# GpSimd block that builds the unpacking matrix for the two-stage packed binary convolution

A Trainium2 kernel in raw Bass, reviewed for correctness before it was run.

## The reference

~~~python
import numpy as np
import jax
import jax.numpy as jnp
def _softmax(x, axis=-1):
    return jax.nn.softmax(x, axis=axis)
def _gelu(x):
    return jax.nn.gelu(x, approximate=True)
def _silu(x):
    return jax.nn.silu(x)
def _sigmoid(x):
    return jax.nn.sigmoid(x)
def _layernorm(x, axis=-1, eps=1e-5):
    m = jnp.mean(x, axis=axis, keepdims=True)
    v = jnp.var(x, axis=axis, keepdims=True)
    return (x - m) / jnp.sqrt(v + eps)
def _scatter_add(tgt, idx, src, axis=0):
    return tgt.at[idx].add(src)
def _segment_sum(src, seg, n):
    return jax.ops.segment_sum(src, seg, n)
kernel_name = 'mk_conv_seq_d1_conv_nchw256_86b073'
def setup_inputs(seed: int = 0):
    np.random.seed(seed)
    _w = jnp.asarray
    def _rec_inputs():
        import jax
        import jax.numpy as jnp
        _gk = jax.random.key(seed)
        x = -0.0002091 + 1 * jax.random.normal(jax.random.fold_in(_gk, 1), (32, 256, 56, 56), jnp.float32)
        return x
    x = _rec_inputs()
    def _L0_conv_setup():
        import jax, jax.numpy as jnp
        import numpy as np
        EPS = 1e-05
        @jax.custom_vjp
        def binarize(x):
            return jnp.where(x >= 0, 1.0, -1.0).astype(x.dtype)
        def _bin_fwd(x):
            return (binarize(x), x)
        def _bin_bwd(x, g):
            return (g * (jnp.abs(x) <= 1.0).astype(g.dtype),)
        binarize.defvjp(_bin_fwd, _bin_bwd)
        def bconv3x3(x, w, stride=1):
            bx = binarize(x)
            bw = binarize(w)
            return jax.lax.conv_general_dilated(bx, bw, window_strides=(stride, stride), padding=[(1, 1), (1, 1)], dimension_numbers=('NCHW', 'OIHW', 'NCHW'))
        def bn(x, gamma, beta, mean, var):
            inv = gamma / jnp.sqrt(var + EPS)
            return x * inv[None, :, None, None] + (beta - mean * inv)[None, :, None, None]
        def channel_shuffle(x, groups=2):
            b, c, h, w = x.shape
            x = x.reshape(b, groups, c // groups, h, w)
            x = jnp.transpose(x, (0, 2, 1, 3, 4))
            return x.reshape(b, c, h, w)
        def hardtanh(x):
            return jnp.clip(x, -1.0, 1.0)
        key = jax.random.key(seed)
        ks = jax.random.split(key, 13)
        P = 128
        inp = {'x': jax.random.normal(ks[0], (32, 2 * P, 56, 56), jnp.float32), 'w1': jax.random.normal(ks[1], (P, P, 3, 3), jnp.float32) * 0.05, 'w2': jax.random.normal(ks[2], (P, P, 3, 3), jnp.float32) * 0.05, 'bn1_gamma': jax.random.uniform(ks[3], (P,), jnp.float32, 0.5, 1.5), 'bn1_beta': jax.random.normal(ks[4], (P,), jnp.float32) * 0.1, 'bn1_mean': jax.random.normal(ks[5], (P,), jnp.float32), 'bn1_var': jax.random.uniform(ks[6], (P,), jnp.float32, 0.5, 1.5), 'bn2_gamma': jax.random.uniform(ks[7], (P,), jnp.float32, 0.5, 1.5), 'bn2_beta': jax.random.normal(ks[8], (P,), jnp.float32) * 0.1, 'bn2_mean': jax.random.normal(ks[9], (P,), jnp.float32), 'bn2_var': jax.random.uniform(ks[10], (P,), jnp.float32, 0.5, 1.5), 'move0_bias': jax.random.normal(ks[11], (P,), jnp.float32) * 0.01, 'move1_bias': jax.random.normal(ks[12], (P,), jnp.float32) * 0.01}
        return inp
    _L0_conv_all = _L0_conv_setup()
    _L0_conv_in = {k: v for k, v in _L0_conv_all.items() if k in ('w1', 'w2', 'bn1_gamma', 'bn1_beta', 'bn1_mean', 'bn1_var', 'bn2_gamma', 'bn2_beta', 'bn2_mean', 'bn2_var', 'move0_bias', 'move1_bias', )}
    del _L0_conv_all
    return {
        "x": x,
        "L0_conv_w1": _L0_conv_in["w1"],
        "L0_conv_w2": _L0_conv_in["w2"],
        "L0_conv_bn1_gamma": _L0_conv_in["bn1_gamma"],
        "L0_conv_bn1_beta": _L0_conv_in["bn1_beta"],
        "L0_conv_bn1_mean": _L0_conv_in["bn1_mean"],
        "L0_conv_bn1_var": _L0_conv_in["bn1_var"],
        "L0_conv_bn2_gamma": _L0_conv_in["bn2_gamma"],
        "L0_conv_bn2_beta": _L0_conv_in["bn2_beta"],
        "L0_conv_bn2_mean": _L0_conv_in["bn2_mean"],
        "L0_conv_bn2_var": _L0_conv_in["bn2_var"],
        "L0_conv_move0_bias": _L0_conv_in["move0_bias"],
        "L0_conv_move1_bias": _L0_conv_in["move1_bias"],
    }
def reference(x, L0_conv_w1, L0_conv_w2, L0_conv_bn1_gamma, L0_conv_bn1_beta, L0_conv_bn1_mean, L0_conv_bn1_var, L0_conv_bn2_gamma, L0_conv_bn2_beta, L0_conv_bn2_mean, L0_conv_bn2_var, L0_conv_move0_bias, L0_conv_move1_bias):
    import jax
    import jax.numpy as jnp
    def _L0_conv_ref(x, w1, w2, bn1_gamma, bn1_beta, bn1_mean, bn1_var, bn2_gamma, bn2_beta, bn2_mean, bn2_var, move0_bias, move1_bias):
        import jax, jax.numpy as jnp
        import numpy as np
        EPS = 1e-05
        @jax.custom_vjp
        def binarize(x):
            return jnp.where(x >= 0, 1.0, -1.0).astype(x.dtype)
        def _bin_fwd(x):
            return (binarize(x), x)
        def _bin_bwd(x, g):
            return (g * (jnp.abs(x) <= 1.0).astype(g.dtype),)
        binarize.defvjp(_bin_fwd, _bin_bwd)
        def bconv3x3(x, w, stride=1):
            bx = binarize(x)
            bw = binarize(w)
            return jax.lax.conv_general_dilated(bx, bw, window_strides=(stride, stride), padding=[(1, 1), (1, 1)], dimension_numbers=('NCHW', 'OIHW', 'NCHW'))
        def bn(x, gamma, beta, mean, var):
            inv = gamma / jnp.sqrt(var + EPS)
            return x * inv[None, :, None, None] + (beta - mean * inv)[None, :, None, None]
        def channel_shuffle(x, groups=2):
            b, c, h, w = x.shape
            x = x.reshape(b, groups, c // groups, h, w)
            x = jnp.transpose(x, (0, 2, 1, 3, 4))
            return x.reshape(b, c, h, w)
        def hardtanh(x):
            return jnp.clip(x, -1.0, 1.0)
        P = w1.shape[0]
        x_act, x_idle = (x[:, :P], x[:, P:])
        residual = x_act
        out = bn(bconv3x3(x_act, w1, stride=1), bn1_gamma, bn1_beta, bn1_mean, bn1_var)
        out = hardtanh(out + residual)
        x_idle = x_idle + move0_bias[None, :, None, None]
        out = channel_shuffle(jnp.concatenate([out, x_idle], axis=1))
        x_act2, x_idle2 = (out[:, :P], out[:, P:])
        residual = x_act2
        out = bn(bconv3x3(x_act2, w2, stride=1), bn2_gamma, bn2_beta, bn2_mean, bn2_var)
        out = hardtanh(out + residual)
        x_idle2 = x_idle2 + move1_bias[None, :, None, None]
        out = channel_shuffle(jnp.concatenate([out, x_idle2], axis=1))
        return out
    def _gn(v, G=32, eps=1e-5):
        B_, C_, H_, W_ = v.shape
        g = v.reshape(B_, G, C_ // G, H_, W_)
        m = jnp.mean(g, axis=(2, 3, 4), keepdims=True)
        s = jnp.var(g, axis=(2, 3, 4), keepdims=True)
        return ((g - m) / jnp.sqrt(s + eps)).reshape(v.shape)
    def _ln_c(v, eps=1e-6):
        m = jnp.mean(v, axis=1, keepdims=True)
        s = jnp.var(v, axis=1, keepdims=True)
        return (v - m) / jnp.sqrt(s + eps)
    def _ln_t(v, eps=1e-5):
        m = jnp.mean(v, axis=-1, keepdims=True)
        s = jnp.var(v, axis=-1, keepdims=True)
        return (v - m) / jnp.sqrt(s + eps)
    def _to_tokens(v):
        B_, C_, H_, W_ = v.shape
        return v.reshape(B_, C_, H_ * W_).transpose(0, 2, 1)
    def _from_tokens(t, like):
        B_, C_, H_, W_ = like.shape
        return t.transpose(0, 2, 1).reshape(B_, C_, H_, W_)
    x = _L0_conv_ref(x, L0_conv_w1, L0_conv_w2, L0_conv_bn1_gamma, L0_conv_bn1_beta, L0_conv_bn1_mean, L0_conv_bn1_var, L0_conv_bn2_gamma, L0_conv_bn2_beta, L0_conv_bn2_mean, L0_conv_bn2_var, L0_conv_move0_bias, L0_conv_move1_bias)
    return x
_drawn_inputs = setup_inputs
def setup_inputs(seed=0):
    import zlib
    import numpy as np
    out = dict(_drawn_inputs(seed))
    spreads = {}
    factors = {'L0_conv_bn2_beta': 4.816, 'L0_conv_bn2_var': 2.829, 'L0_conv_move1_bias': 8.0}
    for name, (base, spread) in spreads.items():
        noise = np.random.default_rng([zlib.crc32(name.encode()), seed]).standard_normal(out[name].shape)
        drawn = base * np.exp(spread * noise) if base else spread * noise
        out[name] = jnp.asarray(drawn.astype(out[name].dtype))
    for name, factor in factors.items():
        out[name] = (out[name] * factor).astype(out[name].dtype)
    return out
~~~

## The kernel before

This version deadlocked:

~~~text
DeadlockException: Deadlock detected!
simulate(): machine quiescent with 10 timeline(s) still parked — deadlock:
  core 0 I-1087: parked on SemWait { wait: SyncWait { sync_type: semaphore, id: 107, ant_name: Some("s_unpack"), wait_mode: sem_ge_imm, wait_value: Some(1), wait_reg: None }, receive_overhead_ns: 12 }
  core 0 I-1450: parked on SemWait { wait: SyncWait { sync_type: semaphore, id: 145, ant_name: Some("conv_ready1"), wait_mode: sem_ge_imm, wait_value: Some(1), wait_reg: None }, receive_overhead_ns: 8 }
  core 0 I-1452: parked on DeviceAcquire { device: Engine { engine: Activation, component: WAIT_STAGE }, role: OTHER, parts: DeviceParts { mask: 65535, mode: 0 } }
  core 0 I-1454: parked on DeviceAcquire { device: Engine { engine: Activation, component: WAIT_STAGE }, role: OTHER, parts: DeviceParts { mask: 65535, mode: 0 } }
  core 0 I-1795: parked on SemWait { wait: SyncWait { sync_type: semaphore, id: 96, ant_name: Some("barrier_Pool_Activation_PE_DVE_SP_gather"), wait_mode: sem_ge_imm, wait_value: Some(4), wait_reg: None }, receive_overhead_ns: 8 }
  core 0 I-591: parked on SemWait { wait: SyncWait { sync_type: semaphore, id: 145, ant_name: Some("conv_ready1"), wait_mode: sem_ge_imm, wait_value: Some(1), wait_reg: None }, receive_overhead_ns: 7 }
  core 0 I-593: parked on DeviceAcquire { device: Engine { engine: DVE, component: WAIT_STAGE }, role: OTHER, parts: DeviceParts { mask: 65535, mode: 0 } }
[cut]
~~~

~~~python
import concourse.bass as bass
from concourse import mybir
from contextlib import ExitStack
IMAGES = 32
P = 128
HALF = P // 2
SIDE = 56
PIX = SIDE * SIDE
TAPS = 9
EPS = 1e-5
RADIX = 2047.0
ROUNDER = 1.5 * 2.0 ** 23
HROWS = SIDE // 2
VROWS = HROWS + 2
PITCH = SIDE + 2
CHUNK_ROWS = 7
CHUNKS = HROWS // CHUNK_ROWS
CHUNK = CHUNK_ROWS * SIDE
BANK = 512
HPIX = HROWS * SIDE
MAIN_SLOTS = 8
SIDE_SLOTS = 4
STEPS = IMAGES + 3
AHEAD = 4
GAMMA, BETA, MEAN, VAR, MOVE0, MOVE1 = 0, 2, 4, 6, 8, 9
def steps(fori, unroll, head, turns):
    for c in range(head):
        yield 0, c
    with fori(0, turns) as it:
        for c in range(head, head + unroll):
            yield it, c
    for c in range(head, STEPS - unroll * turns):
        yield turns, c
def image(it, c, unroll=MAIN_SLOTS):
    if isinstance(it, int) and not 0 <= unroll * it + c < IMAGES:
        return None
    return it * unroll + c
def main_slot(it, c):
    return c % MAIN_SLOTS, it + c // MAIN_SLOTS
def side_slot(it, c):
    return c % SIDE_SLOTS, it * (MAIN_SLOTS // SIDE_SLOTS) + c // SIDE_SLOTS
def binary_block(nc, x, w1, w2, params, out):
    fp32, fp16 = mybir.dt.float32, mybir.dt.float16
    ALU, ACT = mybir.AluOpType, mybir.ActivationFunctionType
    ctx = ExitStack()
    with ctx:
        def sb(name, shape, dt):
            return ctx.enter_context(nc.sbuf_tensor(name, shape, dt))
        def sem(name):
            return ctx.enter_context(nc.semaphore(name))
        main = [sb(f"main{s}", [P, PIX], fp32) for s in range(MAIN_SLOTS)]
        side = [sb(f"side{s}", [P, PIX], fp32) for s in range(SIDE_SLOTS)]
        upper = [sb(f"upper{k}", [P, VROWS * SIDE], fp16) for k in (1, 2)]
        lower = [sb(f"lower{k}", [P, VROWS * SIDE], fp16) for k in (1, 2)]
        packed = [sb(f"packed{k}", [P, 2 + VROWS * PITCH + 2], fp16) for k in (1, 2)]
        rounded = [sb(f"rounded{k}", [P, HPIX], fp32) for k in (1, 2)]
        low_conv = [sb(f"low_conv{k}", [P, HPIX], fp16) for k in (1, 2)]
        signs = [sb(f"signs{k}", [P, TAPS * P], fp16) for k in (1, 2)]
        unpack = sb("unpack", [P, P], fp16)
        par = sb("par", [P, 10], fp32)
        t = sb("t", [P, 32], fp32)
        conv = [ctx.enter_context(nc.psum_tensor(f"conv{k}", [P, CHUNKS * BANK], fp32)) for k in (1, 2)]
        raw_w = [main[MAIN_SLOTS - 1][:, k * TAPS * P:(k + 1) * TAPS * P] for k in (0, 1)]
        sv, ss, sr, sq, inv = (t[:, 2 * k:2 * k + 2] for k in range(5))
        bias, gain, low, high = (t[:, 2 * k:2 * k + 2] for k in range(5, 9))
        shift = t[:, 18:19]
        thresh = t[:, 19:20]
        side_add = t[:, 20:21]
        mean_inv = t[:, 22:24]
        clip_bias = t[:, 24:26]
        s_par = sem("s_par")
        s_w = sem("s_w")
        s_var = sem("s_var")
        s_sqrt = sem("s_sqrt")
        s_chain = sem("s_chain")
        s_params = sem("s_params")
        s_unpack0 = sem("s_unpack0")
        s_unpack = sem("s_unpack")
        s_signs = sem("s_signs")
        act_in = [sem(f"act_in{s}") for s in range(MAIN_SLOTS)]
        mix_in = [sem(f"mix_in{s}") for s in range(MAIN_SLOTS)]
        main_out = [sem(f"main_out{s}") for s in range(MAIN_SLOTS)]
        side_in = [sem(f"side_in{s}") for s in range(SIDE_SLOTS)]
        side_out = [sem(f"side_out{s}") for s in range(SIDE_SLOTS)]
        halves_ready = [sem(f"halves_ready{k}") for k in (1, 2)]
        packed_ready = [sem(f"packed_ready{k}") for k in (1, 2)]
        conv_ready = [sem(f"conv_ready{k}") for k in (1, 2)]
        rounded_ready = [sem(f"rounded_ready{k}") for k in (1, 2)]
        low_ready = [sem(f"low_ready{k}") for k in (1, 2)]
        up_ready = [sem(f"up_ready{k}") for k in (1, 2)]
        low_summed = [sem(f"low_summed{k}") for k in (1, 2)]
        up_summed = [sem(f"up_summed{k}") for k in (1, 2)]
        clipped = [sem(f"clipped{k}") for k in (1, 2)]
        moved = sem("moved")
        side_added = sem("side_added")
        out_final = sem("out_final")
        def rows(tile, first, count, pitch=SIDE):
            return tile[:, first * pitch:(first + count) * pitch]
        def bank_view(k):
            return conv[k][:, :].rearrange("p (c n) -> p c n", n=BANK)[:, :, 0:CHUNK]
        def chunk_view(ap):
            return ap.rearrange("p (c n) -> p c n", n=CHUNK)
        block = ctx.enter_context(nc.Block())
        @block.sync
        def _(sp):
            sp.dma_start(par[:, :], params).then_inc(s_par, 16)
            def channels(n, first, count):
                return x[bass.ds(n, 1), first:first + count, :].rearrange("a p n -> (a p) n")
            def load_act(it, c, reused=True):
                slot, turn = main_slot(it, c)
                if reused:
                    sp.wait_ge(main_out[slot], turn * 32)
                sp.dma_start(main[slot][:, :], channels(image(it, c), 0, P)).then_inc(act_in[slot], 16)
            def load_side(it, c, reused=True):
                slot, turn = side_slot(it, c)
                if reused:
                    sp.wait_ge(side_out[slot], turn * 32)
                sp.dma_start(side[slot][0:HALF, :], channels(image(it, c), P + HALF, HALF)).then_inc(side_in[slot], 16)
            def load_mix(it, c):
                slot, turn = main_slot(it, c)
                sp.wait_ge(moved, image(it, c) + 1)
                sp.dma_start(main[slot][HALF:P, :], channels(image(it, c), P, HALF)).then_inc(mix_in[slot], 16)
            def store(n, tile, first, channel, done):
                dst = out[bass.ds(n, 1), :, channel, :].rearrange("a j n -> (a j) n")
                sp.dma_start(dst, tile[first:first + HALF, :]).then_inc(done, 16)
            load_act(0, 0, reused=False)
            for k, w in enumerate((w1, w2)):
                sp.dma_start(raw_w[k], w).then_inc(s_w, 16)
            load_act(0, 1, reused=False)
            load_side(0, 0, reused=False)
            for c in range(2, AHEAD):
                load_act(0, c, reused=False)
            for it, c in steps(sp.Fori, MAIN_SLOTS, head=4, turns=3):
                peeled = isinstance(it, int) and it == 0
                if image(it, c + AHEAD) is not None:
                    if peeled and c + AHEAD == MAIN_SLOTS - 1:
                        sp.wait_ge(s_signs, 1)
                    load_act(it, c + AHEAD, reused=not peeled or c + AHEAD >= MAIN_SLOTS)
                if image(it, c + 1) is not None:
                    load_side(it, c + 1, reused=not peeled or c + 1 >= SIDE_SLOTS)
                n = image(it, c - 1)
                if n is not None:
                    load_mix(it, c - 1)
                    slot = side_slot(it, c - 1)[0]
                    store(n, side[slot], HALF, 1, side_out[slot])
                    sp.wait_ge(side_added, n + 1)
                    store(n, side[slot], 0, 3, side_out[slot])
                n = image(it, c - 3)
                if n is not None:
                    slot = main_slot(it, c - 3)[0]
                    sp.wait_ge(out_final, n + 1)
                    store(n, main[slot], HALF, 2, main_out[slot])
                    store(n, main[slot], 0, 0, main_out[slot])
            for s in range(SIDE_SLOTS):
                sp.wait_ge(side_out[s], 32 * (IMAGES // SIDE_SLOTS))
            for s in range(MAIN_SLOTS):
                sp.wait_ge(main_out[s], 32 * (IMAGES // MAIN_SLOTS))
        @block.vector
        def _(dve):
            links = [0]
            def link(ins):
                links[0] += 1
                ins.then_inc(s_chain, 1)
                dve.wait_ge(s_chain, links[0])
            def pack(k, src, thr, n, reused=True):
                if reused:
                    dve.wait_ge(packed_ready[k], n)
                nc.vector.tensor_scalar(rows(upper[k], 1, HROWS + 1), rows(src, 0, HROWS + 1), thr, (RADIX + 1) / 2,
                                        ALU.is_ge, ALU.subtract)
                nc.vector.tensor_scalar(rows(lower[k], 0, HROWS + 1), rows(src, HROWS - 1, HROWS + 1), thr, RADIX,
                                        ALU.is_ge, ALU.mult).then_inc(halves_ready[k], 1)
                dve.wait_ge(halves_ready[k], n + 1)
                if reused:
                    dve.wait_ge(conv_ready[k], n)
                inner = packed[k][:, 2:2 + VROWS * PITCH].rearrange("p (r c) -> p r c", c=PITCH)[:, :, 0:SIDE]
                nc.vector.tensor_tensor(inner, upper[k][:, :].rearrange("p (r c) -> p r c", c=SIDE),
                                        lower[k][:, :].rearrange("p (r c) -> p r c", c=SIDE),
                                        ALU.add).then_inc(packed_ready[k], 1)
            def sum_low(k, tile, n):
                dve.wait_ge(low_ready[k], n + 1)
                nc.vector.scalar_tensor_tensor(out=rows(tile, HROWS, HROWS), in0=low_conv[k][:, :],
                                               scalar=gain[:, k:k + 1], in1=rows(tile, HROWS, HROWS),
                                               op0=ALU.mult, op1=ALU.add).then_inc(low_summed[k], 1)
            def sum_up(k, tile, n):
                dve.wait_ge(up_ready[k], n + 1)
                x_up = chunk_view(rows(tile, 0, HROWS))
                nc.vector.scalar_tensor_tensor(out=x_up, in0=bank_view(k), scalar=gain[:, k:k + 1], in1=x_up,
                                               op0=ALU.mult, op1=ALU.add).then_inc(up_summed[k], 1)
            def clip(k, tile, n):
                dve.wait_ge(low_summed[k], n + 1)
                dve.wait_ge(up_summed[k], n + 1)
                nc.vector.tensor_scalar(tile[:, :], tile[:, :], high[:, k:k + 1], low[:, k:k + 1],
                                        ALU.min, ALU.max).then_inc(clipped[k], 1)
            for k in (0, 1):
                nc.vector.memset(rows(upper[k], 0, 1), -RADIX / 2)
                nc.vector.memset(rows(lower[k], VROWS - 1, 1), RADIX / 2)
                ins = nc.vector.memset(packed[k][:, :], 0.0)
            link(ins)
            dve.wait_ge(s_par, 16)
            nc.vector.tensor_scalar(sv, par[:, VAR:VAR + 2], EPS, None, ALU.add).then_inc(s_var, 1)
            dve.wait_ge(act_in[0], 16)
            pack(0, main[0], 0.0, 0, reused=False)
            dve.wait_ge(s_w, 32)
            for k in (0, 1):
                link(nc.vector.tensor_scalar(signs[k][:, :], raw_w[k], 0.0, 2.0, ALU.is_ge, ALU.mult))
                ins = nc.vector.tensor_scalar(signs[k][:, :], signs[k][:, :], 1.0, None, ALU.subtract)
            ins.then_inc(s_signs, 1)
            dve.wait_ge(s_sqrt, 1)
            link(nc.vector.reciprocal(sr, ss))
            link(nc.vector.tensor_tensor(sq, sv, sr, ALU.mult))
            link(nc.vector.tensor_tensor(sr, ss, sq, ALU.add))
            link(nc.vector.tensor_scalar(sq, sr, 0.5, None, ALU.mult))
            link(nc.vector.reciprocal(sr, sq))
            link(nc.vector.tensor_tensor(inv, par[:, GAMMA:GAMMA + 2], sr, ALU.mult))
            link(nc.vector.tensor_tensor(mean_inv, par[:, MEAN:MEAN + 2], inv, ALU.mult))
            link(nc.vector.tensor_tensor(bias, par[:, BETA:BETA + 2], mean_inv, ALU.subtract))
            link(nc.vector.tensor_scalar(gain, inv, 2.0, None, ALU.mult))
            link(nc.vector.tensor_copy(shift[0:HALF, :], bias[0:HALF, 0:1]))
            link(nc.vector.tensor_copy(shift[HALF:P, :], par[HALF:P, MOVE0:MOVE0 + 1]))
            link(nc.vector.tensor_scalar(thresh, shift, -1.0, None, ALU.mult))
            link(nc.vector.tensor_copy(clip_bias[:, 0:1], bias[:, 0:1]))
            link(nc.vector.tensor_tensor(clip_bias[:, 1:2], bias[:, 1:2], shift, ALU.add))
            link(nc.vector.tensor_scalar(low, clip_bias, -1.0, -1.0, ALU.mult, ALU.add))
            link(nc.vector.tensor_scalar(high, clip_bias, -1.0, 1.0, ALU.mult, ALU.add))
            link(nc.vector.tensor_tensor(side_add[0:HALF, :], par[0:HALF, MOVE0:MOVE0 + 1],
                                         par[0:HALF, MOVE1:MOVE1 + 1], ALU.add))
            nc.vector.tensor_tensor(side_add[HALF:P, :], bias[HALF:P, 0:1], par[HALF:P, MOVE1:MOVE1 + 1],
                                    ALU.add).then_inc(s_params, 1)
            dve.wait_ge(s_params, 1)
            for it, c in steps(dve.Fori, MAIN_SLOTS, head=4, turns=3):
                now, before, last, ahead = (image(it, c + d) for d in (0, -2, -3, 1))
                if last is not None:
                    tile = main[main_slot(it, c - 3)[0]]
                    sum_low(1, tile, last)
                    sum_up(1, tile, last)
                if before is not None:
                    slot, turn = main_slot(it, c - 2)
                    dve.wait_ge(mix_in[slot], turn * 16 + 16)
                    dve.wait_ge(clipped[0], before + 1)
                    pack(1, main[slot], thresh, before, reused=last is not None)
                if last is not None:
                    clip(1, tile, last)
                if ahead is not None:
                    slot, turn = main_slot(it, c + 1)
                    dve.wait_ge(act_in[slot], turn * 16 + 16)
                    pack(0, main[slot], 0.0, ahead)
                if now is not None:
                    tile = main[main_slot(it, c)[0]]
                    sum_low(0, tile, now)
                    sum_up(0, tile, now)
                    clip(0, tile, now)
        @block.tensor
        def _(pe):
            def taps(k, first, count):
                for tap in range(first, first + count):
                    kh, kw = divmod(tap, 3)
                    for chunk in range(CHUNKS):
                        at = 2 + (chunk * CHUNK_ROWS + kh) * PITCH + kw - 1
                        window = packed[k][:, at:at + CHUNK_ROWS * PITCH].rearrange("p (r c) -> p r c", c=PITCH)
                        ins = nc.tensor.matmul(conv[k][:, chunk * BANK:chunk * BANK + CHUNK],
                                               signs[k][:, tap * P:(tap + 1) * P], window[:, :, 0:SIDE],
                                               start=(tap == 0), stop=(tap == TAPS - 1))
                return ins
            def take_off(k, n):
                pe.wait_ge(low_ready[k], n + 1)
                for chunk in range(CHUNKS):
                    ins = nc.tensor.matmul(conv[k][:, chunk * BANK:chunk * BANK + CHUNK], unpack[:, :],
                                           low_conv[k][:, chunk * CHUNK:(chunk + 1) * CHUNK],
                                           start=False, stop=True, skip_group_check=True)
                ins.then_inc(up_ready[k], 1)
            pe.wait_ge(s_signs, 1)
            pe.wait_ge(s_unpack, 1)
            for it, c in steps(pe.Fori, 1, head=3, turns=IMAGES - 3):
                now, before, last = (image(it, c - d, 1) for d in (0, 2, 3))
                if now is not None:
                    pe.wait_ge(packed_ready[0], now + 1)
                    if not isinstance(now, int) or now > 0:
                        pe.wait_ge(up_summed[0], now)
                    taps(0, 0, 5)
                if last is not None:
                    take_off(1, last)
                if now is not None:
                    taps(0, 5, TAPS - 5).then_inc(conv_ready[0], 1)
                if before is not None:
                    pe.wait_ge(packed_ready[1], before + 1)
                    if last is not None:
                        pe.wait_ge(up_summed[1], before)
                    taps(1, 0, 4)
                if now is not None:
                    take_off(0, now)
                if before is not None:
                    taps(1, 4, TAPS - 4).then_inc(conv_ready[1], 1)
        @block.scalar
        def _(act_engine):
            act_engine.wait_ge(s_var, 1)
            nc.scalar.activation(ss, sv, ACT.Sqrt).then_inc(s_sqrt, 1)
            act_engine.wait_ge(s_params, 1)
            def round_low(k, n):
                act_engine.wait_ge(conv_ready[k], n + 1)
                nc.scalar.activation(chunk_view(rounded[k][:, :]), bank_view(k), ACT.Copy, bias=ROUNDER,
                                     scale=1.0 / RADIX).then_inc(rounded_ready[k], 1)
            def narrow_low(k, n, reused):
                act_engine.wait_ge(rounded_ready[k], n + 1)
                if reused:
                    act_engine.wait_ge(low_summed[k], n)
                    act_engine.wait_ge(up_ready[k], n)
                nc.scalar.activation(low_conv[k][:, :], rounded[k][:, :], ACT.Copy, bias=-ROUNDER,
                                     scale=1.0).then_inc(low_ready[k], 1)
            for it, c in steps(act_engine.Fori, MAIN_SLOTS, head=4, turns=3):
                now, leaving, before, last = (image(it, c - d) for d in (0, 1, 2, 3))
                if leaving is not None:
                    slot, turn = side_slot(it, c - 1)
                    tile = main[main_slot(it, c - 1)[0]]
                    act_engine.wait_ge(side_in[slot], turn * 16 + 16)
                    act_engine.wait_ge(clipped[0], leaving + 1)
                    nc.scalar.activation(side[slot][HALF:P, :], tile[HALF:P, :], ACT.Identity,
                                         bias=side_add[HALF:P, :]).then_inc(moved, 1)
                if now is not None:
                    round_low(0, now)
                    narrow_low(0, now, reused=not isinstance(now, int) or now > 0)
                if leaving is not None:
                    nc.scalar.activation(side[slot][0:HALF, :], side[slot][0:HALF, :], ACT.Identity,
                                         bias=side_add[0:HALF, :]).then_inc(side_added, 1)
                if last is not None:
                    tile = main[main_slot(it, c - 3)[0]]
                    act_engine.wait_ge(clipped[1], last + 1)
                    nc.scalar.activation(tile[:, :], tile[:, :], ACT.Identity,
                                         bias=clip_bias[:, 1:2]).then_inc(out_final, 1)
                if before is not None:
                    round_low(1, before)
                    narrow_low(1, before, reused=last is not None)
def kernel(x, L0_conv_w1, L0_conv_w2, L0_conv_bn1_gamma, L0_conv_bn1_beta, L0_conv_bn1_mean, L0_conv_bn1_var,
           L0_conv_bn2_gamma, L0_conv_bn2_beta, L0_conv_bn2_mean, L0_conv_bn2_var, L0_conv_move0_bias,
           L0_conv_move1_bias):
    import numpy as np
    import concourse.bacc as bacc
    from concourse.bass_utils import run_bass_kernel_spmd
    even, odd = np.arange(0, P, 2), np.arange(1, P, 2)
    order = np.concatenate([even, odd])
    a = [np.asarray(v) for v in (L0_conv_bn1_gamma, L0_conv_bn2_gamma, L0_conv_bn1_beta, L0_conv_bn2_beta,
                                 L0_conv_bn1_mean, L0_conv_bn2_mean, L0_conv_bn1_var, L0_conv_bn2_var)]
    for k in (1, 3, 5, 7):
        a[k] = a[k][order]
    move0, move1 = np.asarray(L0_conv_move0_bias), np.asarray(L0_conv_move1_bias)
    a += [np.concatenate([move0[HALF:], move0[:HALF]]), move1[np.concatenate([odd, even])]]
    arrays = {
        "x": np.ascontiguousarray(np.asarray(x)).reshape(IMAGES, 2 * P, PIX),
        "w1": np.ascontiguousarray(np.asarray(L0_conv_w1).transpose(1, 2, 3, 0)).reshape(P, TAPS * P),
        "w2": np.ascontiguousarray(np.asarray(L0_conv_w2)[order][:, order].transpose(1, 2, 3, 0)).reshape(P, TAPS * P),
        "params": np.ascontiguousarray(np.stack(a, axis=1)),
    }
    nc = bacc.Bacc("TRN2", target_bir_lowering=False, num_devices=1)
    aps = {n: nc.dram_tensor(n, v.shape, mybir.dt.float32, kind="ExternalInput").ap() for n, v in arrays.items()}
    out = nc.dram_tensor("out", (IMAGES, HALF, 4, PIX), mybir.dt.float32, kind="ExternalOutput").ap()
    binary_block(nc, aps["x"], aps["w1"], aps["w2"], aps["params"], out)
    r = run_bass_kernel_spmd(nc, [arrays], core_ids=[0])
    return r.results[0]["out"].reshape(IMAGES, 2 * P, SIDE, SIDE)
~~~

## The change

The kernel runs two binarized 3x3 convolutions per image. It packs the upper and lower half image into one fp16 operand as `upper + 2047*lower`, so a single pass of matmuls serves both halves. The lower sum is recovered by scaling and rounding, and it is then subtracted from PSUM by a matmul with `unpack`, a diagonal of -2047. The change adds a GpSimd block that zeroes `unpack`, puts `-RADIX` on the diagonal with `affine_select`, and signals `s_unpack`, for which the TensorEngine waits before its first matmul.

~~~diff
--- before.py
+++ after.py
@@ -328,8 +328,14 @@
                                          bias=clip_bias[:, 1:2]).then_inc(out_final, 1)
                 if before is not None:
                     round_low(1, before)
                     narrow_low(1, before, reused=last is not None)
+        @block.gpsimd
+        def _(pool):
+            nc.gpsimd.memset(unpack[:, :], 0.0).then_inc(s_unpack0, 1)
+            pool.wait_ge(s_unpack0, 1)
+            nc.gpsimd.affine_select(out=unpack[:, :], in_=unpack[:, :], compare_op=ALU.not_equal, fill=-RADIX,
+                                    base=0, pattern=[[-1, P]], channel_multiplier=1).then_inc(s_unpack, 1)
 def kernel(x, L0_conv_w1, L0_conv_w2, L0_conv_bn1_gamma, L0_conv_bn1_beta, L0_conv_bn1_mean, L0_conv_bn1_var,
            L0_conv_bn2_gamma, L0_conv_bn2_beta, L0_conv_bn2_mean, L0_conv_bn2_var, L0_conv_move0_bias,
            L0_conv_move1_bias):
     import numpy as np
~~~

## The check

The check is the build for the chip, then a run in the instruction-level simulator with its race detector on. The run must end, and the outputs must be finite and agree with the reference within bounds. The ways it can end:

A. it passes
B. a data race: two accesses to the same memory (SBUF, PSUM or DRAM) that nothing orders, a PSUM bank conflict among them
C. a semaphore race: a wait that different increments can meet, or an increment or clear that is not ordered with a wait and can change what the wait sees
D. deadlock or hang: instructions wait on each other for ever, whether the build finds the cycle, the simulator stops, or the run times out
E. NaN or inf turns up in an output or on the way
F. wrong values: finite, but they differ from the reference by more than the check allows
G. a read of memory that was never written or still holds another tile's data, or an access out of bounds
H. the build refuses the kernel: no space, an operand or instruction that the hardware rules do not allow, or a check of the builder such as low-precision accumulation
I. the chip stops the program with an error

## The review, before the run

**The new block.** `memset` increments `s_unpack0`, the pool waits for 1, and `affine_select` then works in place. The affine value is p - j. `not_equal` keeps the zero off the diagonal and `fill=-RADIX` lands on it. -2047 is exact in fp16. Outside this block only PE reads `unpack`, after `pe.wait_ge(s_unpack, 1)`. The parked list fits this one missing increment: PE on `s_unpack`, with ACT and DVE on `conv_ready1 >= 1`. The preamble up to `s_params` has therefore already run, but the loops have not.

**Cycle check at a general step c.**
- PE's `taps(0,…)` for c needs `packed_ready[0]` and `up_summed[0]`, both from DVE step c-1.
- `take_off(1, c-3)` needs `low_ready[1]` from the end of ACT step c-1.
- DVE's `sum_up(1, c-3)` follows that `take_off`, and then `pack(1, c-2)` runs. Its `mix_in` load is issued at SP step c-1, after ACT's `moved` in step c-1.
- PE's `taps(1,…)` follows that pack. `take_off(0,c)` follows ACT's `narrow_low(0,c)`, and DVE's `sum_up(0,c)` comes last.
- SP step c reloads the slot of image c-4, whose stores were issued at step c-1. It reloads the side slot of image c-3, stored at step c-2.

Every wait points backwards, so no cycle was found.

**Trips.** The main `steps` covers 0–3, then 3×8 steps 4–27, then 28–34. PE covers 0–2, 3–31, 32–34. The tail's `None` cases agree across engines. `main_out` gains 32 per turn (4 turns, 128) and `side_out` 32 per turn (8 turns, 256), matching the closing waits. Slot 0 is reloaded for image 8 at `turn*32 = 32`, after both stores of image 0. Waits on semaphores shared by two DMAs ask for the full 32.

**Buffers reused.**
- `raw_w` lies in `main[7]`. Image 7 is loaded at step 3 behind `sp.wait_ge(s_signs, 1)`.
- `packed` is rewritten after `conv_ready[k] >= n`, `upper`/`lower` after `packed_ready[k] >= n`.
- `low_conv` is rewritten after both readers: `low_summed[k] >= n` and `up_ready[k] >= n`.
- `load_mix` overwrites `main[HALF:P]` only after `moved`, which follows `clipped[0]`.
- `side[HALF:P]` is rewritten after `side_in`, whose load itself waited for `side_out`.

**PSUM.** Each `conv` tensor takes four banks, 392 of 512 columns used per bank, eight banks in all. Interleaved groups are in different banks, so one group's `start` cannot clear the other's bits. `take_off` uses `start=False` on elements already written, so it adds, as the Trainium skill's "PSUM — Partial Sum Buffer" states. ACT reads between `conv_ready` and `low_ready`, DVE between `up_ready` and `up_summed`; PE stays out of those banks meanwhile.

**Indices and layout.** The largest window ends at 1337 + 406 = 1743, inside 1744. Column padding is zeroed by memset. Row padding uses ∓1023.5, giving ±1023.5 and ±0.5 after the add, all exact in fp16. The even/odd order of `w2`, the parameters, both biases and output lanes 0–3 matches the two shuffles.

**Numerics.** Both half-sums are integers, at most 576 in size, because each tap contributes 128 signs. 576/2047 = 0.28, so rounding finds the lower sum. PSUM magnitudes stay near 1.2 million, with halves still exact in fp32. `gain = 2*inv` restores the scale. The second binarization compares with `-shift` rather than adding first. A flip needs a value within about 1e-6 of zero, where the terms are small, so at most a rare one is expected.

**Least trust.** In `pack`, only the second `tensor_scalar` increments `halves_ready`, yet the add reads both outputs. `signs` and the opening memsets do likewise. This rests on the Vector engine finishing in order; its queue is strict FIFO according to the Trainium skill's "TensorE: Matmul & The Clock Gate". Each consumer does wait for the last writer's completion. The second place is `ACT.Copy` with an immediate `bias=ROUNDER`: if that bias were not applied, the split would be wrong.

Chances: A 86%, B 4%, C 1%, D 2%, E 1%, F 4%, G 1%, H 1%, I 0%.

Forecast: A.

## The result

The version passed the check.

## Why

**The missing increment.** In the earlier version, `pe.wait_ge(s_unpack, 1)` stands in the TensorEngine's block before its loop, and no line increments `s_unpack`. The holder does not exist.

The other parked engines wait further down the chain. The semaphore named `conv_ready1` is `conv_ready[0]`, and only PE's `taps(0, 5, TAPS - 5).then_inc(conv_ready[0], 1)` raises it, after that wait. ACT's wait for 1 is `round_low(0, 0)`. DVE's wait for 1 is inside `pack(0, …)` for image 1 at step 0.

The new block supplies the increment, and the run then ends. This pair of runs settles the cause of the deadlock.

**Order inside the block.** `pool.wait_ge(s_unpack0, 1)` puts the memset before the in-place `affine_select`, and only the second instruction signals `s_unpack`. Had the memset signalled it, PE could have read the matrix while it was still being written (not run).

**Contents of the matrix.** `base=0`, `pattern=[[-1, P]]` and `channel_multiplier=1` give p - j, so `fill=-RADIX` falls on the diagonal. With the opposite comparison, or with `fill=RADIX`, `take_off` would leave wrong upper sums in PSUM (not run). The pass speaks for both choices.

**The pipeline behind the wait.** No matmul ran in the earlier version, so this pass is the first evidence for most of the loops.
- `conv[k]` passes from PE to ACT by `conv_ready`, back by `low_ready`, to DVE by `up_ready` and back by `up_summed`. Without `pe.wait_ge(up_summed[0], now)`, new taps would race DVE's read (not run).
- `low_conv[k]` has two readers, and `narrow_low` waits for both, `low_summed[k] >= n` and `up_ready[k] >= n`. ACT's own earlier wait on `clipped[k]` already implies both counts, because `clip` waits for `low_summed` and `up_summed`, and `sum_up` waits for `up_ready`; dropping either wait alone would therefore not open a race (not run).
- `raw_w` lies in `main[7]`. Image 7 is loaded at step 3, behind `sp.wait_ge(s_signs, 1)`.
- Image 8 reuses slot 0 and waits for 32, which is both stores of image 0.

**Two outputs, one signal.** In `pack` only the second `tensor_scalar` increments `halves_ready`, yet the add reads both outputs. The race detector accepted this. The Trainium skill's "VectorE: DVE Perf Modes" reports that a semaphore, or one intervening Vector instruction, removed the stale reads it measured. Here `upper` has one intervening instruction before its reader, and the semaphore wait is for that instruction's completion, not for the writer's own.

**Numbers.** Packed values are ±1023 and ±1024 inside, ±1023.5 in the first padding row, ±0.5 in the last, and 0 in the padding columns. All are exact in fp16. Each half-sum is at most 1152 × 0.5 = 576, so the upper sum shifts the quotient by at most 576/2047 = 0.28 and rounding returns the lower sum. If both `ACT.Copy` steps ignored their bias, that fraction would stay in `low_conv`, to fp16 precision, and be subtracted from the upper half (not run).

**Space.** The buffers need 194,792 bytes per partition, about 190 KiB. The earlier version, with the same allocations, built and reached the simulator.

**Not settled.** The error bounds and measured errors are not printed, so the numeric margin is unknown. It is also unknown whether any second binarization flipped near its threshold.

## On a chip

A simulator pass does not show that a ScalarE `Copy` on the chip applies the immediate `bias=ROUNDER` and rounds the sum to fp32, on which the whole split rests. The Trainium skill's "ScalarE activation tables: per-element evaluation and per-set limits" says that `Copy` gets operand handling of its own but not what that does to the bias. Nothing shown settles it for `Copy`.

## The review in hindsight

The forecast was right. Two steps decided it. The first matched the parked list to one semaphore that nobody raised. The second treated the loops as new code and placed the waits it named at step c or earlier ("Every wait points backwards"), with the slot counts 32, 128 and 256 to close it.

One statement is inexact: "the loops have not" run. The semaphore named `conv_ready1` is index 0, and the only Vector wait on it for the value 1 is in `pack(0, …)` for image 1. DVE was therefore already inside step 0. The conclusion stands, because no matmul had run.

One check is missing. SBUF space is never counted, although letter H covers it. The earlier run closes it: the same allocations had already built, which left only the new block open to a refusal.

For the two outputs behind one signal, the review leans on a strict FIFO queue, which describes the order of issue. Each consumer does wait for the last writer's completion, and with the Vector engine finishing in order that covers the earlier writer. The doubt about `ACT.Copy` was fair, and the pass answers it for the simulator only.

## What to carry to other kernels

In a deadlock listing, look first for the parked wait whose semaphore no line of the code increments; the other parked engines may only stand behind it. Map printed semaphore names to indices before placing a wait, since a name may count from 1 where the code counts from 0. After the missing increment is added, review everything behind that wait as code that has never run: buffer reuse, PSUM hand-overs and loop tails, with numbers. The earlier run proves only the build and what ran before the stop.
